# A change to a kernel

A Trainium2 kernel in raw Bass. Each change is traced through the code before it is run; then its result is given, and at the end why.

## The inputs

From the reference program:

~~~python
kernel_name = 'mk_adaln_d1_jaxref_r8_7e6d00'
_drawn_inputs = setup_inputs
def setup_inputs(seed: int=0):
    np.random.seed(seed)
    _w = jnp.asarray
    def _L0_attn_setup():
        import jax, jax.numpy as jnp
        import numpy as np
        B, S, D = (8, 256, 128)
        EPS = 1e-07
        def _loc_weights(steps):
            idx = jnp.arange(steps)
            location = jnp.abs(idx[None, :] - idx[:, None]).astype(jnp.float32)
            lw = 1.0 / (location + EPS) * (location != 0).astype(jnp.float32)
            return lw
        key = jax.random.key(seed)
        kx, kw = jax.random.split(key)
        x = jax.random.normal(kx, (B, S, D), dtype=jnp.float32)
        limit = float(np.sqrt(6.0 / (D + D)))
        W = jax.random.uniform(kw, (D, D), dtype=jnp.float32, minval=-limit, maxval=limit)
        b = jnp.zeros((D,), dtype=jnp.float32)
        return {'x': x, 'W': W, 'b': b}
    _L0_attn_in = _L0_attn_setup()
    def _L0_ffn_setup():
        import jax, jax.numpy as jnp
        import numpy as np
        D_MODEL, D_FF, N_EXPERTS, TOP_K = (128, 512, 8, 2)
        BATCH, SEQ = (2, 256)
        key = jax.random.key(seed)
        ks = jax.random.split(key, 10)
        s = 0.02
        return {'x': jax.random.normal(ks[0], (BATCH, SEQ, D_MODEL), jnp.float32), 'Wg': jax.random.normal(ks[1], (D_MODEL, N_EXPERTS), jnp.float32) * s, 'W1': jax.random.normal(ks[2], (N_EXPERTS, D_MODEL, D_FF), jnp.float32) * s, 'b1': jnp.zeros((N_EXPERTS, D_FF), jnp.float32), 'W2': jax.random.normal(ks[3], (N_EXPERTS, D_FF, D_MODEL), jnp.float32) * s, 'b2': jnp.zeros((N_EXPERTS, D_MODEL), jnp.float32), 'Ws1': jax.random.normal(ks[4], (D_MODEL, D_FF), jnp.float32) * s, 'bs1': jnp.zeros((D_FF,), jnp.float32), 'Ws2': jax.random.normal(ks[5], (D_FF, D_MODEL), jnp.float32) * s, 'bs2': jnp.zeros((D_MODEL,), jnp.float32)}
    _L0_ffn_in = _L0_ffn_setup()
    _L0_c = _w((lambda *s: np.random.randn(*s).astype(np.float32) * 0.05)(8, 128))
    _L0_wmod = _w((lambda *s: np.random.randn(*s).astype(np.float32) * 0.05)(128, 6 * 128) * 128 ** (-0.5))
    _d = {'L0_attn_x': _L0_attn_in['x'], 'L0_attn_W': _L0_attn_in['W'], 'L0_attn_b': _L0_attn_in['b'], 'L0_ffn_Wg': _L0_ffn_in['Wg'], 'L0_ffn_W1': _L0_ffn_in['W1'], 'L0_ffn_b1': _L0_ffn_in['b1'], 'L0_ffn_W2': _L0_ffn_in['W2'], 'L0_ffn_b2': _L0_ffn_in['b2'], 'L0_ffn_Ws1': _L0_ffn_in['Ws1'], 'L0_ffn_bs1': _L0_ffn_in['bs1'], 'L0_ffn_Ws2': _L0_ffn_in['Ws2'], 'L0_ffn_bs2': _L0_ffn_in['bs2'], 'L0_c': _L0_c, 'L0_wmod': _L0_wmod}
    _x0 = _d['L0_attn_x']
    _d['L0_attn_x'] = jax.random.normal(jax.random.fold_in(jax.random.key(seed), 1), (8, 1024, 128), dtype=_x0.dtype)
    del _x0
    return _d
def setup_inputs(seed=0):
    import zlib
    import numpy as np
    out = dict(_drawn_inputs(seed))
    spreads = {'L0_attn_b': (0.0, 0.8),
     'L0_ffn_b1': (0.0, 0.8),
     'L0_ffn_b2': (0.0, 0.462),
     'L0_ffn_bs1': (0.0, 0.8),
     'L0_ffn_bs2': (0.0, 0.336)}
    factors = {'L0_attn_W': 8.0,
     'L0_ffn_Wg': 2.872,
     'L0_ffn_W1': 5.207,
     'L0_ffn_W2': 4.073,
     'L0_ffn_Ws1': 3.706,
     'L0_ffn_Ws2': 2.849}
    for name, (base, spread) in spreads.items():
        noise = np.random.default_rng([zlib.crc32(name.encode()), seed]).standard_normal(out[name].shape)
        drawn = base * np.exp(spread * noise) if base else spread * noise
        out[name] = jnp.asarray(drawn.astype(out[name].dtype))
    for name, factor in factors.items():
        out[name] = (out[name] * factor).astype(out[name].dtype)
    return out
~~~

## The kernel

This version passes the check below. Parts that the changes do not touch are left out, as marked.

~~~python
from contextlib import ExitStack
import numpy as np
import concourse.bass as bass
from concourse import mybir
F32 = mybir.dt.float32
F32R = mybir.dt.float32r
I32 = mybir.dt.int32
U32 = mybir.dt.uint32
ALU = mybir.AluOpType
ACT = mybir.ActivationFunctionType
AX = mybir.AxisListType
P = 128
B, S, D = 8, 1024, 128
G = S // P
T = B * S
E, F = 8, 512
C = F // P
HALVES = 2
PART = C // HALVES
TILE = 512
SMALL = 256
K = TILE // P
REGION = T + SMALL
ROW = D + 2
LARGE_TILES = 24
SMALL_TILES = (2 * T - LARGE_TILES * TILE) // SMALL + E - 1
ROW_TILES = LARGE_TILES + SMALL_TILES
SPARE = E * REGION
X_ROWS = SPARE + SMALL
Z_ROWS = 2 * T
NOWHERE = 2 * Z_ROWS
W2_AT, B1_AT, B2_AT = F, F + C * D, F + C * D + C
PACK = B2_AT + D
MOD = 6 * D
EPS_ATT = 1e-7
EPS_LN = 1e-5
SHARED_TILES = T // TILE
FRONT = 8
RING = 3
CYCLE = 2 * RING
CYCLES = (ROW_TILES + 1) // CYCLE
AHEAD = 3 + (B - 2) // 2
assert LARGE_TILES * TILE <= 2 * T - E * (TILE - 1) + TILE - 1
assert LARGE_TILES == SMALL_TILES + 1 and ROW_TILES + 1 == CYCLES * CYCLE
def rows_of(pos):
    return TILE if pos % 2 == 0 else SMALL
def sent_before(i, pos):
    n = 16 * (TILE + SMALL) // P * i
    return n if pos < RING else n + 16 * rows_of(pos - RING) // P
def sent_in_all(par):
    return sent_before(CYCLES, par) - (16 * rows_of(CYCLE - 1) // P if par == RING - 1 else 0)
def ahead(i, pos, by):
    return (i, pos + by) if pos + by < CYCLE else (i + 1, pos + by - CYCLE)
def loads(i):
    return 16 * (i + 1)
class Chain:
    def __init__(self, eng, sem, start):
        self.eng, self.sem, self.start, self.n = eng, sem, start, 0
    def __call__(self, ins, wait=True):
        ins.then_inc(self.sem, 1)
        self.n += 1
        if wait:
            self.eng.wait_ge(self.sem, self.now())
    def now(self):
        return self.start + self.n
def adaln_moe(nc, x, c_t, wmod, w_att, b_att, wg, packs, out):
    with ExitStack() as ctx:
        def sb(name, shape, dt=F32):
            return ctx.enter_context(nc.sbuf_tensor(name, shape, dt))
        def ps(name, shape):
            return ctx.enter_context(nc.psum_tensor(name, shape, F32))
        def sem(name):
            return ctx.enter_context(nc.semaphore(name))
        rows_x = nc.dram_tensor("rows_x", [X_ROWS, ROW], F32).ap()
        rows_z = nc.dram_tensor("rows_z", [Z_ROWS, D], F32).ap()
        mod_rows = nc.dram_tensor("mod_rows", [B, 5, D], F32).ap()
        ident = sb("ident", [P, P])
        before = sb("before", [P, P])
# ... lines 79 to 92 left out
        w_ring = sb("w_ring", [P, RING * PACK])
        wmod_sb = w_ring[:, 0:MOD]
        mod = sb("mod", [P, B, 5, D])
        mod_col = sb("mod_col", [D, 4, B])
        res = sb("res", [P, B * G, D])
# ... lines 98 to 106 left out
        NORMAL, ROWS = G * (D + 1), G * ROW
# ... lines 108 to 112 left out
        w_exp = [w_ring[:, i * PACK:(i + 1) * PACK] for i in range(RING)]
# ... lines 114 to 171 left out
        hidden = [work[:, i * C * TILE:(i + 1) * C * TILE].rearrange("p (c n) -> p c n", c=C) for i in range(RING)]
        tile_y = [sb(f"tile_y{i}", [P, K, D]) for i in range(RING)]
# ... lines 174 to 177 left out
        yacc = [value[:, 0, :], value[:, 1, :], misc[:, :]]
        xt_ps = value[:, 2, :]
# ... lines 180 to 257 left out
        padded = sem("padded")
        x_loaded = [sem(f"x_loaded{i}") for i in range(CYCLE)]
        w_loaded = [sem(f"w_loaded{i}") for i in range(CYCLE)]
        xt_ps_ready = sem("xt_ps_ready")
        x_hi_ready = sem("x_hi_ready")
        x_split = sem("x_split")
        w_hi_ready = sem("w_hi_ready")
        w_split = sem("w_split")
        tagged = sem("tagged")
        up_ready = sem("up_ready")
        hidden_ready = sem("hidden_ready")
        down_ready = sem("down_ready")
        y_evac = sem("y_evac")
        y_step = sem("y_step")
        y_ready = sem("y_ready")
        y_sent = [sem(f"y_sent{i}") for i in range(RING)]
        z_loaded = [sem(f"z_loaded{i}") for i in range(B)]
        fin_step = sem("fin_step")
        bias_step = sem("bias_step")
        fin_ready = sem("fin_ready")
        stored = sem("stored")
        x_v = x.rearrange("(b p g) d -> p b (g d)", b=B, p=P, g=G)
        out_v = out.rearrange("(b p g) d -> b p (g d)", b=B, p=P, g=G)
        z_v = rows_z.rearrange("(k b p g) d -> b p k (g d)", k=2, b=B, p=P, g=G)
        ROUTE, CHOOSE = 20, 8
        z_at = [h2_t[:, 0:2 * S], h2_t[:, 2 * S:4 * S], work[:, 4 * S:6 * S],
                rows_all[:, 0:2 * S], rows_all[:, 2 * S:4 * S], w_ring[:, 0:2 * S]]
        z_order = [b for i in range(B // 2) for b in (B // 2 + i, i)]
        z_slot = {b: z_at[i % len(z_at)] for i, b in enumerate(z_order)}
        fin_parts = [p for i in range(B // 2 - 1) for p in ((B // 2 + i, 0), (i, None), (B // 2 + i, 1))]
        fin_parts += [(B // 2 - 1, None), (B - 1, 0), (B - 1, 1)]
        block = ctx.enter_context(nc.Block())
        def wait(eng, on, count):
            if not isinstance(count, int) or count > 0:
                eng.wait_ge(on, count)
        def exists(b):
            return not isinstance(b, int) or 0 <= b < B
        def batches(eng, batch):
            for b in range(B):
                batch(b, b % 2)
        def wait_alone(eng, *waits):
            for on, v in waits:
                wait(eng, on, v)
                if not isinstance(v, int):
                    eng.sem_inc(places_passed, 1)
        @block.sync
        def _(sp):
            for b in range(B):
                if b == 1:
                    sp.wait_ge(cond_loaded, 32)
                sp.dma_start(res[:, b * G:(b + 1) * G, :].rearrange("p g d -> p (g d)"), x_v[:, b, :]).then_inc(x_in[min(b, 2)], 16)
            sp.dma_start(w_shared[:, :], packs[E]).then_inc(shared_loaded, 16)
            def load_weights(j, pos):
                e = sp.value_load(table_e[0:1, :, :].rearrange("p m o -> p (m o)")[:, bass.ds(j, 1)], min_val=0, max_val=E - 1)
                sp.dma_start(w_exp[pos][:, :], packs[bass.ds(e, 1), :, :].rearrange("e p n -> (e p) n")).then_inc(w_loaded[pos], 16)
            def load_rows(j, pos):
                n = rows_of(pos)
                r = sp.value_load(table_r[0:1, :, :].rearrange("p m o -> p (m o)")[:, bass.ds(j, 1)], min_val=0, max_val=X_ROWS - n)
                sp.dma_start(tile_x[pos][:, :, :].rearrange("p k r -> p (k r)"),
                             rows_x[bass.ds(r, n), :].rearrange("(p k) r -> p (k r)", p=P)).then_inc(x_loaded[pos], 16)
            sp.wait_ge(const_ready, 1)
            sp.dma_start(rows_x[SPARE:X_ROWS, :].rearrange("(p k) r -> p (k r)", p=P),
                         pad_rows[:, :, :].rearrange("p k r -> p (k r)")).then_inc(padded, 16)
            sp.wait_ge(mod_ready, 1)
            for to, at in ((slice(0, 2), slice(0, 2)), (slice(2, 5), slice(3, 6))):
                sp.dma_start(mod_rows[:, to, :], mod_8[:, at, :]).then_inc(mod_stored, 16)
            sp.wait_ge(mod_stored, 32)
            sp.dma_start(mod[:, :, :, :].rearrange("p b m d -> p (b m d)"),
                         mod_rows.rearrange("(o b) m d -> o (b m d)", o=1).to_broadcast([P, B * 5 * D])).then_inc(mod_loaded, 16)
            sp.wait_ge(counted, 1)
            for e in range(E):
                at = sp.value_load(pad_at[0:1, e:e + 1], min_val=0, max_val=SPARE - SMALL)
                sp.dma_start(rows_x[bass.ds(at, SMALL), :].rearrange("(p k) r -> p (k r)", p=P),
                             pad_rows[:, :, :].rearrange("p k r -> p (k r)")).then_inc(padded, 16)
            sp.wait_ge(table_ready, 1)
            for pos in range(RING):
                load_weights(pos, pos)
            sp.wait_ge(padded, 16 * (E + 1))
            for par in range(2):
                sp.wait_ge(scattered[par], 16 * 2 * G * B // 2)
            for pos in range(RING):
                load_rows(pos, pos)
            for pos in range(RING, CYCLE):
                load_weights(pos, pos)
                load_rows(pos, pos)
            def load(i, pos):
                j = CYCLE * i + pos
                wait_alone(sp, (xt_ps_ready, j - CYCLE + 1), (tagged, j - CYCLE + 1))
                load_rows(j, pos)
                wait_alone(sp, (y_evac, FRONT + j - CYCLE + 1))
                load_weights(j, pos)
            with sp.Fori(1, CYCLES - 1) as i:
                for pos in range(CYCLE):
                    load(i, pos)
            for pos in range(CYCLE - 1):
                load(CYCLES - 1, pos)
            for par in range(RING):
                sp.wait_ge(y_sent[par], sent_in_all(par))
            def load_results(b):
                sp.dma_start(z_slot[b].rearrange("p (k n) -> p k n", k=2), z_v[b]).then_inc(z_loaded[b], 16)
            def store(i):
                b, half = fin_parts[i]
                sp.wait_ge(fin_ready, i + 1)
                at = slice(0, G) if half is None else slice(half * K, half * K + K)
                sp.dma_start(out_v[b, :, at.start * D:at.stop * D],
                             res[:, b * G + at.start:b * G + at.stop, :].rearrange("p g d -> p (g d)")).then_inc(stored, 16)
            for b in z_order[:len(z_at)]:
                load_results(b)
            for i in range(len(fin_parts)):
                store(i)
                if i == 2:
                    for b in z_order[len(z_at):]:
                        load_results(b)
            sp.wait_ge(stored, 16 * len(fin_parts))
        @block.gpsimd
        def _(pool):
            def rstd_1(b0, b1):
                pool.wait_ge(ln1_moments, b1)
                rs = rstd[:, b0 * G:b1 * G]
                nc.gpsimd.tensor_scalar(rs, moments[:, b0 * G:b1 * G, 1], EPS_LN, None, ALU.add).then_inc(ln1_pool_step, b1 - b0)
                pool.wait_ge(ln1_pool_step, b1)
                nc.gpsimd.tensor_tensor(rs, rs, minus_half[:, 0:(b1 - b0) * G], ALU.pow).then_inc(ln1_rstd, b1 - b0)
            step = Chain(pool, const_step, 0)
            nc.gpsimd.iota(lw_from[:, :].rearrange("p (g q) -> p g q", q=P), pattern=[[1, G], [G, P]],
                           base=0, channel_multiplier=-G, allow_small_or_imprecise_dtypes=True).then_inc(distance_ready, 1)
            step(nc.gpsimd.memset(minus_half[:, :], -0.5), wait=False)
            step(nc.gpsimd.memset(ident[:, :], 0.0), wait=False)
# ... lines 385 to 399 left out
            step(nc.gpsimd.iota(expert_no[:, :, :], pattern=[[0, G], [1, E]], base=0, channel_multiplier=0,
                                allow_small_or_imprecise_dtypes=True), wait=False)
            step(nc.gpsimd.iota(token_no[:, :], pattern=[[1, G]], base=0, channel_multiplier=G,
                                allow_small_or_imprecise_dtypes=True), wait=False)
            step(nc.gpsimd.iota(region_at[:, :], pattern=[[REGION, E]], base=0, channel_multiplier=0,
                                allow_small_or_imprecise_dtypes=True), wait=False)
            step(nc.gpsimd.iota(tile_no[:, :, :], pattern=[[1, LARGE_TILES], [0, E]], base=0, channel_multiplier=0,
                                allow_small_or_imprecise_dtypes=True), wait=False)
            step(nc.gpsimd.iota(pad_rows[:, :, D:D + 1].bitcast(I32), pattern=[[0, SMALL // P]], base=NOWHERE, channel_multiplier=0))
            nc.gpsimd.tensor_copy(carry[0:1, :], region_at[0:1, :]).then_inc(const_ready, 1)
            def modulation():
# ... lines 411 to 418 left out
                attention = mod_8[:, 0:2, :]
                nc.gpsimd.tensor_tensor(attention, attention, mod_8[:, 2:3, :].to_broadcast([B, 2, D]), ALU.mult).then_inc(mod_ready, 1)
            def add_shift(b):
                pool.wait_ge(ln1_xhat, b + 1)
                if b == 0:
                    pool.wait_ge(ln1_half, 1)
                    pool.wait_ge(mod_loaded, 16)
                r = res[:, b * G:b * G + G, :]
                nc.gpsimd.tensor_tensor(r, r, mod[:, b:b + 1, 0, :].to_broadcast([P, G, D]), ALU.add).then_inc(shift_added, 1)
            def rstd_2(b):
                pool.wait_ge(ln2_moments, b + 1)
                nc.gpsimd.tensor_scalar(rstd2[:, :], moments2[:, :, 1], EPS_LN, None, ALU.add).then_inc(ln2_pool_step, 1)
                pool.wait_ge(ln2_pool_step, b + 1)
                nc.gpsimd.tensor_tensor(rstd2[:, :], rstd2[:, :], minus_half[:, 0:G], ALU.pow).then_inc(ln2_rstd, 1)
            def scale_rows(b):
                pool.wait_ge(ln2_xhat, b + 1)
                wait(pool, scattered[b % 2], 16 * 2 * G * (b // 2))
                wait(pool, second_rows, b - 1)
                scale = mod[:, b:b + 1, 3, :].to_broadcast([P, G, D])
                nc.gpsimd.tensor_tensor(rows_1[b % 2][:, :, 0:D], xhat2[:, :, :], scale, ALU.mult).then_inc(ln2_mod_step, 1)
            def shift_rows(b):
                pool.wait_ge(ln2_mod_step, b + 1)
                shift_ = mod[:, b:b + 1, 2, :].to_broadcast([P, G, D])
                to = rows_1[b % 2][:, :, 0:D]
                nc.gpsimd.tensor_tensor(to, to, shift_, ALU.add).then_inc(ln2_h, 1)
            def scatter(b, m):
                k, g = m // G, m % G
                nc.gpsimd.indirect_dma_start(rows_x[:, :], bass.IndirectOffsetOnAxis(ap=slot[b % 2][:, k, g:g + 1], axis=0),
                                             (rows_1, rows_2)[k][b % 2][:, g, :], None).then_inc(scattered[b % 2], 16)
            FIRST = 4
            LATE = 2 * G - 2 * (G - FIRST)
            def sends(b, t):
                if t < FIRST:
                    return [(b - 3, 2 * G - LATE + 2 * t + i) for i in range(2)]
                each = 2 if b < B - 1 else 3
                return [(b - 2, each * (t - FIRST) + i) for i in range(each)]
            def send_one(b, m):
                if exists(b):
                    if m == 0:
                        pool.wait_ge(slots_ready, b + 1)
                    if m == G:
                        pool.wait_ge(second_rows, b + 1)
                    scatter(b, m)
            def send_step(b, t, i):
                groups = sends(b, t)
                if i < len(groups):
                    send_one(*groups[i])
# ... lines 466 to 510 left out
            def second_batch(b):
                rstd_2(b - 1)
                scale_rows(b - 1)
                shift_rows(b - 1)
                rstd_1(AHEAD, B)
# ... lines 516 to 564 left out
            def clear_own():
                pool.wait_ge(lw_ready, 1)
                own = lw[:, (G - 1) * P:G * P]
                nc.gpsimd.affine_select(out=own, in_=own, compare_op=ALU.not_equal, fill=0.0,
                                        base=0, pattern=[[-1, P]], channel_multiplier=1).then_inc(lw_cleared, 1)
# ... lines 570 to 574 left out
            def send_next():
                b, m = next(order)
                if m == 0:
                    pool.wait_ge(slots_ready, b + 1)
                if m == G:
                    pool.wait_ge(*((last_second, 1) if b == B - 1 else (second_rows, b + 1)))
                scatter(b, m)
            send_next()
# ... lines 583 to 596 left out
            send_next()
            pool.wait_ge(hidden_ready, 5)
            send_next()
            send_next()
# ... lines 601 to 607 left out
            send_next()
            pool.wait_ge(hidden_ready, 9)
            send_next()
            send_next()
            send_next()
            send_next()
            pool.wait_ge(hidden_ready, 12)
            send_next()
            send_next()
# ... lines 617 to 620 left out
            send_next()
            def send(i, pos, paced=True):
                par, n = pos % RING, FRONT + CYCLE * i + pos
                if rows_of(pos) == TILE:
                    steps = [None, (up_ready, HALVES * (n + 3)), (down_ready, n + 2), (up_ready, HALVES * (n + 4))]
                else:
                    steps = [None, (down_ready, n + 2)]
                wait_alone(pool, (y_ready, CYCLE * i + pos + 1))
                for k in range(rows_of(pos) // P):
                    if paced and steps[k]:
                        on, count = steps[k]
                        wait_alone(pool, (on, count))
                    nc.gpsimd.indirect_dma_start(rows_z[:, :], bass.IndirectOffsetOnAxis(ap=tags[pos][:, k, 0:1].bitcast(I32), axis=0),
                                                 tile_y[par][:, k, :], None, bounds_check=Z_ROWS - 1, oob_is_err=False).then_inc(y_sent[par], 16)
            with pool.Fori(0, CYCLES - 1) as i:
                for pos in range(CYCLE):
                    send(i, pos)
            for pos in range(CYCLE - 1):
                send(CYCLES - 1, pos, paced=(pos < CYCLE - 3))
        @block.scalar
        def _(act):
            act.dma_start(c_sb[:, :], c_t).then_inc(cond_loaded, 16)
            act.dma_start(wmod_sb[:, :], wmod).then_inc(cond_loaded, 16)
            act.dma_start(watt_sb[:, :], w_att).then_inc(small_loaded, 16)
            act.dma_start(batt_sb[:, :], b_att).then_inc(small_loaded, 16)
            act.dma_start(wg_sb[:, :], wg).then_inc(small_loaded, 16)
            def modulation():
                act.wait_ge(mod_ps_ready, 1)
                nc.scalar.activation(mod_8[:, :, :].rearrange("b (h m) d -> b h (m d)", h=2), value[0:B, 0:2, 0:MOD // 2], ACT.Copy).then_inc(mod_evac, 1)
            def normalise(b, g0=0, g1=G):
                if g0 == 0:
                    act.wait_ge(ln1_ready, b + 1)
                    wait(act, value_used, b - 2)
                for g in range(g0, g1):
# ... lines 655 to 659 left out
                elif b == 0:
                    ins.then_inc(ln1_half, 1)
            def transposed(b, par, half, bank=misc[:, :]):
                wait_alone(act, (ht_ps_ready, 2 * b + half + 1))
                at = slice(half * 512, half * 512 + 512)
                nc.scalar.activation(h_f[half], bank, ACT.Identity,
                                     scale=mod_col[:, 2, bass.ds(b, 1)], bias=mod_col[:, 0, bass.ds(b, 1)]).then_inc(ht_ready, 1)
                act.wait_ge(ht_ready, 2 * b + half + 1)
                nc.scalar.activation(h_hi[par][:, at], h_f[half], ACT.Copy).then_inc(h_hi_ready, 1)
            def queries(b, par, half, bank=misc[:, :]):
                act.wait_ge(qt_ps_ready, 2 * b + half + 1)
                nc.scalar.activation(q_hi[par][:, half * 512:half * 512 + 512], bank, ACT.Identity,
                                     bias=batt_sb[:, 0:1]).then_inc(q_hi_ready, 1)
            def weights(b, t):
                act.wait_ge(score_used, G * b + t + 1)
                nc.scalar.activation(prob[:, t % 4, :], prob[:, t % 4, :], ACT.Tanh).then_inc(tanh_done, 1)
                act.wait_ge(tanh_done, G * b + t + 1)
                nc.scalar.activation(prob[:, t % 4, :], prob[:, t % 4, :], ACT.Exp).then_inc(exp_done, 1)
            def second_copy(b):
                act.wait_ge(ln2_h, b + 1)
                nc.scalar.activation(rows_2[b % 2][:, :, 0:D], rows_1[b % 2][:, :, 0:D], ACT.Copy).then_inc(second_rows, 1)
            def stage_h2t(b, half, bank=misc[:, :]):
                act.wait_ge(h2t_ps_ready, 2 * b + half + 1)
                nc.scalar.activation(h2_t[:, b * S + half * 512:b * S + half * 512 + 512], bank, ACT.Identity,
                                     scale=mod_col[:, 3, b:b + 1], bias=mod_col[:, 1, b:b + 1]).then_inc(h2t_staged, 1)
            def gap_exponent(b):
                act.wait_ge(gap_ready, b + 1)
                nc.scalar.activation(gap_e[:, :], gap[:, :], ACT.Exp).then_inc(gap_exp, 1)
# ... lines 688 to 780 left out
            def split_x(n, par, src):
                wait(act, up_ready, HALVES * (n - 1))
                rows = src.shape[-1]
                nc.scalar.activation(xt_hi[par][:, 0:rows], src, ACT.Copy).then_inc(x_hi_ready, 1)
            def split_w(par, w):
                nc.scalar.activation(w1_hi[par], w[:, 0:F], ACT.Copy).then_inc(w_hi_ready, 1)
# ... lines 787 to 794 left out
            def shared_rows(n):
                return h2_t[:, n * TILE:(n + 1) * TILE]
# ... lines 797 to 822 left out
            def expert_w(i, pos):
                act.wait_ge(w_loaded[pos], loads(i))
                act.wait_ge(up_ready, HALVES * (FRONT + CYCLE * i + pos - 1))
                split_w((pos + 1) % 2, w_exp[pos])
            def expert_x(i, pos):
                act.wait_ge(xt_ps_ready, CYCLE * i + pos + 1)
                split_x(FRONT + CYCLE * i + pos, pos % 2, xt_ps[:, 0:rows_of(pos)])
            def expert_relu(i, pos):
                relu(FRONT + CYCLE * i + pos, w_exp[pos], pos % RING, rows_of(pos))
            def expert(i, pos):
                expert_relu(*ahead(i, pos, 1))
                expert_w(*ahead(i, pos, 3))
                expert_x(*ahead(i, pos, 3))
# ... lines 836 to 847 left out
            def last_x(i):
                n = FRONT + ROW_TILES + i
                act.wait_ge(up_ready, HALVES * (n - 1))
                split_x(n, n % 2, shared_rows(FRONT + i))
# ... lines 852 to 862 left out
        def _(dve):
# ... lines 864 to 873 left out
            def moments_1(b):
                moments_of(b, stats, moments[:, b * G:(b + 1) * G, :], ln1_step, ln1_moments,
                           (x_in[min(b, 2)], 16 * (1 if b < 2 else B - 2)))
            def shift_1(b0, b1):
                dve.wait_ge(ln1_rstd, b1)
                nc.vector.scalar_tensor_tensor(out=shift[:, b0 * G:b1 * G], in0=moments[:, b0 * G:b1 * G, 0], scalar=-1.0,
                                               in1=rstd[:, b0 * G:b1 * G], op0=ALU.mult, op1=ALU.mult).then_inc(ln1_ready, b1 - b0)
            def moments_2(b):
                moments_of(b, stats2, moments2, ln2_step, ln2_moments, (att_added, b + 1))
            lw_chain = Chain(dve, lw_step, 0)
            def location_weights(i):
                at = slice(2 * P * i, 2 * P * i + 2 * P)
                nc.vector.reciprocal(lw_from[:, at], lw_from[:, at]).then_inc(lw_ready, 1)
            def silu_rest():
                step = Chain(dve, silu_step, 0)
                dve.wait_ge(silu_exp, 1)
                step(nc.vector.tensor_scalar(silu[:, :], silu[:, :], 1.0, None, ALU.add))
                step(nc.vector.reciprocal(silu[:, :], silu[:, :]))
                nc.vector.tensor_tensor(silu[:, :], silu[:, :], c_sb[:, :], ALU.mult).then_inc(silu_ready, 1)
            def normalise_half():
                dve.wait_ge(ln1_rstd, 1)
                for g in range(G // 2, G):
                    ins = nc.vector.tensor_scalar(normal[0][:, g, 0:D], res[:, g, :], moments[:, g, 0:1], rstd[:, g:g + 1], ALU.subtract, ALU.mult)
                ins.then_inc(ln1_xhat, 1)
            def columns():
                dve.wait_ge(col_ps_ready, 1)
                nc.vector.tensor_copy(mod_col[:, 0:2, :].rearrange("p m b -> p (m b)"), misc[:, 0:2 * B])
                nc.vector.tensor_scalar(mod_col[:, 2:4, :].rearrange("p m b -> p (m b)"), misc[:, 2 * B:4 * B], 1.0, None, ALU.add).then_inc(col_ready, 1)
            def mirror(i):
                dve.wait_ge(mirror_ps_ready, i + 1)
                at = slice((G // 2 - 1) * P, (G - 1) * P) if i == 0 else slice(0, (G // 2 - 1) * P)
                nc.vector.tensor_copy(lw[:, at], misc[:, 0:at.stop - at.start]).then_inc(mirrored, 1)
            def split_h(b, par, half):
                at = slice(half * 512, half * 512 + 512)
                dve.wait_ge(h_hi_ready, 2 * b + half + 1)
                nc.vector.tensor_tensor(h_lo[par][:, at], h_f[half], h_hi[par][:, at].bitcast(F32), ALU.subtract).then_inc(h_split, 1)
            def split_q(b, par, half, bank=misc[:, :]):
                at = slice(half * 512, half * 512 + 512)
                dve.wait_ge(q_hi_ready, 2 * b + half + 1)
                nc.vector.scalar_tensor_tensor(out=q_lo[par][:, at], in0=bank, scalar=batt_sb[:, 0:1], in1=q_hi[par][:, at].bitcast(F32),
                                               op0=ALU.add, op1=ALU.subtract).then_inc(qt_ready, 1)
# ... lines 915 to 956 left out
            def attend(b):
                dve.wait_ge(value_step, G * b + G)
                for i in range(3):
                    n = min(3, G - 3 * i)
                    sums_of = value[:, i, 0:n * (D + 1)].rearrange("p (s d) -> p s d", d=D + 1)
                    ins = nc.vector.tensor_tensor(others[:, 3 * i:3 * i + n, :], sums_of, normal[b % 3][:, 3 * i:3 * i + n, :], ALU.subtract)
                ins.then_inc(value_used, 1)
# ... lines 964 to 975 left out
            def add_attended(b):
                dve.wait_ge(att_scaled, b + 1)
                dve.wait_ge(shift_added, b + 1)
                r = res[:, b * G:b * G + G, :]
                nc.vector.tensor_tensor(r, r, others[:, :, 0:D], ALU.add).then_inc(att_added, 1)
# ... lines 981 to 1009 left out
            def take_ranks(b):
                dve.wait_ge(rank_ps_ready, b + 1)
                rank = misc[:, 0:E].rearrange("p (o e) -> p o e", o=1).to_broadcast([P, G, E])
                nc.vector.tensor_tensor(place[:, :, :], earlier[:, 0:G, :], rank, ALU.add).then_inc(rank_used, 1)
                nc.vector.tensor_tensor(carry[:, :], carry[:, :], earlier[:, G, :], ALU.add).then_inc(carried, 1)
# ... lines 1015 to 1036 left out
            def split_x(n, par, src):
                dve.wait_ge(x_hi_ready, n + 1)
                rows = src.shape[-1]
                nc.vector.tensor_tensor(xt_lo[par][:, 0:rows], src, xt_hi[par][:, 0:rows].bitcast(F32), ALU.subtract).then_inc(x_split, 1)
            def split_w(m, par, w):
                dve.wait_ge(w_hi_ready, m + 1)
                nc.vector.tensor_tensor(w1_lo[par], w[:, 0:F], w1_hi[par].bitcast(F32), ALU.subtract).then_inc(w_split, 1)
# ... lines 1044 to 1149 left out
            def shared_rows(n):
                return h2_t[:, n * TILE:(n + 1) * TILE]
# ... lines 1152 to 1211 left out
            def total_counts():
                dve.wait_ge(total_ps_ready, 1)
                tables(nc.vector.tensor_tensor(count[:, :], misc[:, 0:E], region_at[:, :], ALU.subtract))
                nc.vector.tensor_tensor(pad_at[:, :], count[:, :], region_at[:, :], ALU.add).then_inc(counted, 1)
# ... lines 1216 to 1226 left out
            def small_tiles():
                tiles_up_to(1, rest, SMALL, SMALL - 1)
            def small_table():
                fill_table(1, sums[:, 1, 3, :], SMALL, SPARE).then_inc(table_ready, 1)
# ... lines 1231 to 1263 left out
            def add_bias(b):
                part = past[:, 0:D // E, :].rearrange("p m (o e) -> p o (m e)", o=1)
                step = Chain(dve, bias_step, 2 * (b - FRONT // 2))
                bias = w_shared[:, B2_AT:PACK].rearrange("p (o d) -> p o d", o=1)
                step(nc.vector.tensor_tensor(part, mod[:, b:b + 1, 4, :], bias, ALU.mult))
                r = res[:, b * G:(b + 1) * G, :]
                step(nc.vector.tensor_tensor(r, r, part.to_broadcast([P, G, D]), ALU.add))
            def expert_split(i, pos):
                j = CYCLE * i + pos
                split_w(1 + j, (pos + 1) % 2, w_exp[pos])
                split_x(FRONT + j, pos % 2, xt_ps[:, 0:rows_of(pos)])
            def expert_tags(i, pos):
                nc.vector.tensor_copy(tags[pos][:, :, :], tile_x[pos][:, :, D:ROW]).then_inc(tagged, 1)
            def evacuate_expert(i, pos):
                j, par, groups = CYCLE * i + pos, pos % RING, rows_of(pos) // P
                wait(dve, y_sent[par], sent_before(i, pos))
                dve.wait_ge(down_ready, FRONT + j + 1)
                bias = w_exp[pos][:, B2_AT:PACK].rearrange("p (o d) -> p o d", o=1).to_broadcast([P, groups, D])
                nc.vector.tensor_tensor(tile_y[par][:, 0:groups, :], yacc[par][:, 0:groups * D].rearrange("p (k d) -> p k d", k=groups),
                                        bias, ALU.add).then_inc(y_evac, 1)
            def weigh_expert(i, pos):
                j, par, groups = CYCLE * i + pos, pos % RING, rows_of(pos) // P
                dve.wait_ge(tagged, j + 1)
                dve.wait_ge(y_evac, FRONT + j + 1)
                for k in range(groups):
                    ins = nc.vector.tensor_scalar(tile_y[par][:, k, :], tile_y[par][:, k, :], tags[pos][:, k, 1:2], None, ALU.mult)
                ins.then_inc(y_ready, 1)
            def expert(i, pos):
                expert_split(*ahead(i, pos, 3))
                evacuate_expert(i, pos)
                expert_tags(*ahead(i, pos, 3))
                weigh_expert(i, pos)
# ... lines 1296 to 1300 left out
            expert_split(0, 2)
            expert_tags(0, 2)
            for pos in range(CYCLE):
                expert(0, pos)
                if 0 < pos <= B - FRONT // 2:
                    add_bias(FRONT // 2 - 1 + pos)
            with dve.Fori(1, CYCLES - 1) as i:
                for pos in range(CYCLE):
                    expert(i, pos)
            for pos in range(CYCLE - 4):
                expert(CYCLES - 1, pos)
            def last_x(i):
                n = FRONT + ROW_TILES + i
                split_x(n, n % 2, shared_rows(FRONT + i))
            fin = Chain(dve, fin_step, 0)
            def add_shared(i):
                b, half = divmod(FRONT + i, 2)
                dve.wait_ge(z_loaded[b], 16)
                dve.wait_ge(down_ready, FRONT + ROW_TILES + i + 1)
                z0, z1 = (z_slot[b][:, k * S + half * TILE:k * S + half * TILE + TILE].rearrange("p (g d) -> p g d", d=D) for k in range(2))
                gate = mod[:, b:b + 1, 4, :].to_broadcast([P, K, D])
                r = res[:, b * G + K * half:b * G + K * half + K, :]
                nc.vector.tensor_tensor(z0, yacc[(i + 2) % RING].rearrange("p (k d) -> p k d", k=K), z0, ALU.add).then_inc(y_evac, 1)
                dve.wait_ge(y_evac, FRONT + ROW_TILES + i + 1)
                fin(nc.vector.tensor_tensor(z0, z0, z1, ALU.add))
                fin(nc.vector.tensor_tensor(z0, z0, gate, ALU.mult))
                nc.vector.tensor_tensor(r, r, z0, ALU.add).then_inc(fin_ready, 1)
            def add_front(b):
                dve.wait_ge(z_loaded[b], 16)
                z0, z1 = (z_slot[b][:, k * S:(k + 1) * S].rearrange("p (g d) -> p g d", d=D) for k in range(2))
                gate = mod[:, b:b + 1, 4, :].to_broadcast([P, G, D])
                r = res[:, b * G:b * G + G, :]
                fin(nc.vector.tensor_tensor(z0, z0, z1, ALU.add))
                fin(nc.vector.tensor_tensor(z0, z0, gate, ALU.mult))
                nc.vector.tensor_tensor(r, r, z0, ALU.add).then_inc(fin_ready, 1)
            last = CYCLE - 4
            split_w(1 + ROW_TILES, (1 + ROW_TILES) % 2, w_shared)
            last_x(0)
            evacuate_expert(CYCLES - 1, last)
            weigh_expert(CYCLES - 1, last)
            last_x(1)
            for pos in range(last + 1, CYCLE - 1):
                evacuate_expert(CYCLES - 1, pos)
                weigh_expert(CYCLES - 1, pos)
            def add_last_shared(i):
                b, half = divmod(FRONT + i, 2)
                z0, z1 = (z_slot[b][:, k * S + half * TILE:k * S + half * TILE + TILE].rearrange("p (g d) -> p g d", d=D) for k in range(2))
                gate = mod[:, b:b + 1, 4, :].to_broadcast([P, K, D])
                r = res[:, b * G + K * half:b * G + K * half + K, :]
                fin(nc.vector.tensor_tensor(z0, z0, z1, ALU.add))
                fin(nc.vector.tensor_tensor(z0, z0, gate, ALU.mult))
                fin(nc.vector.tensor_tensor(r, r, z0, ALU.add), wait=False)
                dve.wait_ge(down_ready, FRONT + ROW_TILES + i + 1)
                nc.vector.tensor_tensor(z1, yacc[(i + 2) % RING].rearrange("p (k d) -> p k d", k=K), gate, ALU.mult).then_inc(y_evac, 1)
                dve.wait_ge(y_evac, FRONT + ROW_TILES + i + 1)
                dve.wait_ge(fin_step, fin.now())
                nc.vector.tensor_tensor(r, r, z1, ALU.add).then_inc(fin_ready, 1)
            last_x(2)
            last_x(3)
            last_x(4)
            add_shared(0)
            add_front(0)
            last_x(5)
            add_shared(1)
            add_shared(2)
            last_x(6)
            add_front(1)
            last_x(7)
            add_shared(3)
            add_shared(4)
            add_front(2)
            add_shared(5)
            add_front(3)
            add_shared(6)
            add_last_shared(7)
        @block.tensor
        def _(pe):
            def columns():
                pe.wait_ge(cond_loaded, 32)
                pe.wait_ge(silu_ready, 1)
                for i, m in enumerate((0, 3, 1, 4)):
                    ins = nc.tensor.matmul(misc[:, i * B:(i + 1) * B], wmod_sb[:, m * D:(m + 1) * D], silu[:, :], start=True, stop=True)
                ins.then_inc(col_ps_ready, 1)
            def misc_rows(src, half, bank=misc):
                for k in range(4):
                    ins = nc.tensor.transpose(bank[:, k * P:(k + 1) * P], src[:, 4 * half + k, 0:D], ident[:, :])
                return ins
            def transpose_h(b, half, bank=misc):
                if b == 0 and not half:
                    pe.wait_ge(ln1_half, 1)
                else:
                    pe.wait_ge(ln1_xhat, b + 1)
                if half and bank is misc:
                    pe.wait_ge(ht_ready, 2 * b + 1)
                if exists(b - 3):
                    pe.wait_ge(rank_used if half else logits_ready, b - 2)
                misc_rows(normal[b % 3], half, bank).then_inc(ht_ps_ready, 1)
            def product(out, left, right):
                (a_hi, a_lo), (b_hi, b_lo) = left, right
                nc.tensor.matmul(out, a_lo, b_hi, start=True, stop=False)
                nc.tensor.matmul(out, a_hi, b_lo, start=False, stop=False)
                return nc.tensor.matmul(out, a_hi, b_hi, start=False, stop=True)
            def queries(b, par, half, bank=misc):
                pe.wait_ge(h_split, 2 * b + 1 + half)
                if bank is misc:
                    pe.wait_ge(ht_ready if not half else qt_ready, 2 * b + 2 - half)
                at = slice(half * 512, half * 512 + 512)
                product(bank[:, :], (watt_hi[:, :], watt_lo[:, :]), (h_hi[par][:, at], h_lo[par][:, at])).then_inc(qt_ps_ready, 1)
            def scores(b, par, t):
                if t == 0:
# ... lines 1411 to 1426 left out
            def transpose_h2(b, half, bank=misc, rows=xhat2):
                pe.wait_ge(ln2_xhat, b + 1)
                if half and bank is misc:
                    pe.wait_ge(h2t_staged, 2 * b + 1)
                misc_rows(rows, half, bank).then_inc(h2t_ps_ready, 1)
            def gate_logits(b):
                pe.wait_ge(h2t_staged, 2 * b + 2)
                for g in range(G):
                    ins = nc.tensor.matmul(misc[:, g * E:(g + 1) * E], h2_t[:, b * S + g * P:b * S + (g + 1) * P], wg_sb[:, :], start=True, stop=True)
                ins.then_inc(logits_ps_ready, 1)
            def ranks(b):
                pe.wait_ge(chosen_ready, b + 1)
                nc.tensor.matmul(misc[:, 0:E], before[:, :], earlier[:, G, :], start=True, stop=False)
                nc.tensor.matmul(misc[:, 0:E], ones[:, :], carry[:, :], start=False, stop=True).then_inc(rank_ps_ready, 1)
# ... lines 1441 to 1555 left out
            def modulation():
                for half in range(2):
                    ins = nc.tensor.matmul(value[0:B, half, 0:MOD // 2], silu[:, :], wmod_sb[:, half * (MOD // 2):(half + 1) * (MOD // 2)], start=True, stop=True)
                ins.then_inc(mod_ps_ready, 1)
# ... lines 1560 to 1570 left out
            def up(n, m, x_par, w_par, rows=TILE, first=False):
                pe.wait_ge(w_split, m + 1)
                pe.wait_ge(x_split, n + 1)
                for c in range(C):
                    if not first and c % PART == 0:
                        pe.wait_ge(hidden_ready, HALVES * (n - 1) + c // PART + 1)
                    at = slice(c * P, (c + 1) * P)
                    ins = product(score[:, c, 0:rows], (w1_hi[w_par][:, at], w1_lo[w_par][:, at]),
                                  (xt_hi[x_par][:, 0:rows], xt_lo[x_par][:, 0:rows]))
                    if c % PART == PART - 1:
                        ins.then_inc(up_ready, 1)
            def down(n, w, par, rows=TILE, first=False, part=None, banks=2):
                part = par if part is None else part
                if not first:
                    pe.wait_ge(y_evac, n + 1 - banks)
                for c in range(C):
                    if c % PART == 0:
                        pe.wait_ge(hidden_ready, HALVES * n + c // PART + 1)
                    for k in range(rows // P):
                        ins = nc.tensor.matmul(yacc[par][:, k * D:(k + 1) * D], hidden[part][:, c, k * P:(k + 1) * P],
                                               w[:, W2_AT + c * D:W2_AT + (c + 1) * D],
                                               start=(c == 0 and k == 0), stop=(c == C - 1), skip_group_check=True)
                ins.then_inc(down_ready, 1)
            def shared_up(n):
                up(n, 0, n % 2, 0, first=(n == 0))
            def shared_down(n):
                down(n, w_shared, n % 2, first=(n < 2))
            def total_ranks():
                pe.wait_ge(carried, B)
                nc.tensor.matmul(misc[:, 0:E], ones[:, :], carry[:, :], start=True, stop=True).then_inc(total_ps_ready, 1)
# ... lines 1601 to 1629 left out
            def transpose_rows(i, pos, first=False):
                pe.wait_ge(x_loaded[pos], loads(i))
                if not first:
                    pe.wait_ge(x_split, FRONT + CYCLE * i + pos)
                for k in range(rows_of(pos) // P):
                    ins = nc.tensor.transpose(xt_ps[:, k * P:(k + 1) * P], tile_x[pos][:, k, 0:D], ident[:, :])
                ins.then_inc(xt_ps_ready, 1)
            def expert_up(i, pos):
                j = CYCLE * i + pos
                up(FRONT + j, 1 + j, pos % 2, (pos + 1) % 2, rows_of(pos))
            def expert_down(i, pos):
                down(FRONT + CYCLE * i + pos, w_exp[pos], pos % RING, rows_of(pos))
            def expert(i, pos):
                expert_up(*ahead(i, pos, 1))
                transpose_rows(*ahead(i, pos, 3))
                expert_down(i, pos)
            transpose_rows(0, 0, True)
            shared_down(FRONT - 1)
            transpose_rows(0, 1)
            expert_up(0, 0)
            transpose_rows(0, 2)
            with pe.Fori(0, CYCLES - 1) as i:
                for pos in range(CYCLE):
                    expert(i, pos)
            for pos in range(CYCLE - 4):
                expert(CYCLES - 1, pos)
            for pos in range(CYCLE - 4, CYCLE - 2):
                expert_up(CYCLES - 1, pos + 1)
                expert_down(CYCLES - 1, pos)
            def last_up(i):
                n = FRONT + ROW_TILES + i
                up(n, 1 + ROW_TILES, n % 2, (1 + ROW_TILES) % 2)
            def last_down(i):
                down(FRONT + ROW_TILES + i, w_shared, (i + 2) % RING, part=i % 2, banks=3)
            pe.wait_ge(h2t_staged, 2 * B)
            last_up(0)
            expert_down(CYCLES - 1, CYCLE - 2)
            for i in range(SHARED_TILES - FRONT):
                if i + 1 < SHARED_TILES - FRONT:
                    last_up(i + 1)
                last_down(i)
def kernel(**inputs):
    from concourse import bacc
    from concourse.bass_utils import run_bass_kernel_spmd
    a = {k.removeprefix("L0_"): np.asarray(v) for k, v in inputs.items()}
    def chunks(w):
        return w.reshape(C, P, D).transpose(1, 0, 2).reshape(P, C * D)
    def pack(w1, b1, w2, b2):
        return np.concatenate([w1, chunks(w2), b1.reshape(C, P).T, np.broadcast_to(b2, (P, D))], axis=1)
    packs = [pack(a["ffn_W1"][e], a["ffn_b1"][e], a["ffn_W2"][e], a["ffn_b2"][e]) for e in range(E)]
    packs.append(pack(a["ffn_Ws1"], a["ffn_bs1"], a["ffn_Ws2"], a["ffn_bs2"]))
    arrays = {
# ... lines 1682 to 1686 left out
    args = [nc.dram_tensor(k, v.shape, mybir.dt.from_np(v.dtype), kind="ExternalInput").ap() for k, v in arrays.items()]
    args.append(nc.dram_tensor("out", (T, D), F32, kind="ExternalOutput").ap())
# ... lines 1689 to 1692 left out
~~~

## The check

Each version is built for the chip and then run in the instruction-level simulator with its race detector on. The run must end, and the outputs must be finite and agree with the reference within bounds. A version can fail by a data race, a semaphore race, a deadlock, NaN or inf, wrong values, a read of memory that it has not written, or a refusal by the build. The simulator fills memory that was never written with NaN and refuses most reads of bytes that still belong to an earlier tile.

## Change 1, to the kernel above

~~~diff
--- before.py
+++ after.py
@@ -270,6 +270,9 @@
         y_evac = sem("y_evac")
         y_step = sem("y_step")
         y_ready = sem("y_ready")
+        half_ready = sem("half_ready")
+        half_evac = sem("half_evac")
+        quarter_scaled = sem("quarter_scaled")
         y_sent = [sem(f"y_sent{i}") for i in range(RING)]
         z_loaded = [sem(f"z_loaded{i}") for i in range(B)]
         fin_step = sem("fin_step")
@@ -353,15 +356,18 @@
                 load(CYCLES - 1, pos)
             for par in range(RING):
                 sp.wait_ge(y_sent[par], sent_in_all(par))
-            def load_results(b):
-                sp.dma_start(z_slot[b].rearrange("p (k n) -> p k n", k=2), z_v[b]).then_inc(z_loaded[b], 16)
+            def load_results(b, n0=0, n1=S):
+                sp.dma_start(z_slot[b].rearrange("p (k n) -> p k n", k=2)[:, :, n0:n1], z_v[b][:, :, n0:n1]).then_inc(z_loaded[b], 16)
             def store(i):
                 b, half = fin_parts[i]
                 sp.wait_ge(fin_ready, i + 1)
                 at = slice(0, G) if half is None else slice(half * K, half * K + K)
                 sp.dma_start(out_v[b, :, at.start * D:at.stop * D],
                              res[:, b * G + at.start:b * G + at.stop, :].rearrange("p g d -> p (g d)")).then_inc(stored, 16)
-            for b in z_order[:len(z_at)]:
+            load_results(z_order[0], 0, TILE)
+            load_results(z_order[1])
+            load_results(z_order[0], TILE, S)
+            for b in z_order[2:len(z_at)]:
                 load_results(b)
             for i in range(len(fin_parts)):
                 store(i)
@@ -635,8 +641,16 @@
             with pool.Fori(0, CYCLES - 1) as i:
                 for pos in range(CYCLE):
                     send(i, pos)
-            for pos in range(CYCLE - 1):
-                send(CYCLES - 1, pos, paced=(pos < CYCLE - 3))
+            for pos in range(CYCLE - 2):
+                send(CYCLES - 1, pos, paced=(pos < CYCLE - 4))
+            par = (CYCLE - 2) % RING
+            for k in range(TILE // P):
+                if k < TILE // P - 1:
+                    pool.wait_ge(quarter_scaled, k + 1)
+                else:
+                    pool.wait_ge(y_ready, ROW_TILES)
+                nc.gpsimd.indirect_dma_start(rows_z[:, :], bass.IndirectOffsetOnAxis(ap=tags[CYCLE - 2][:, k, 0:1].bitcast(I32), axis=0),
+                                             tile_y[par][:, k, :], None, bounds_check=Z_ROWS - 1, oob_is_err=False).then_inc(y_sent[par], 16)
         @block.scalar
         def _(act):
             act.dma_start(c_sb[:, :], c_t).then_inc(cond_loaded, 16)
@@ -1313,9 +1327,41 @@
                 n = FRONT + ROW_TILES + i
                 split_x(n, n % 2, shared_rows(FRONT + i))
             fin = Chain(dve, fin_step, 0)
+            def last_expert():
+                pos, j = CYCLE - 2, ROW_TILES - 1
+                par = pos % RING
+                bias = w_exp[pos][:, B2_AT:PACK].rearrange("p (o d) -> p o d", o=1).to_broadcast([P, 2, D])
+                dve.wait_ge(y_sent[par], sent_before(CYCLES - 1, pos))
+                dve.wait_ge(tagged, j + 1)
+                for half, bank in enumerate((yacc[par], xt_ps)):
+                    dve.wait_ge(*((down_ready, FRONT + j + 1) if half else (half_ready, 1)))
+                    evac = nc.vector.tensor_tensor(tile_y[par][:, 2 * half:2 * half + 2, :],
+                                                   bank[:, 0:2 * D].rearrange("p (k d) -> p k d", k=2), bias, ALU.add)
+                    evac.then_inc(y_evac if half else half_evac, 1)
+                    dve.wait_ge(*((y_evac, FRONT + j + 1) if half else (half_evac, 1)))
+                    for k in (2 * half, 2 * half + 1):
+                        scaled = nc.vector.tensor_scalar(tile_y[par][:, k, :], tile_y[par][:, k, :], tags[pos][:, k, 1:2], None, ALU.mult)
+                        scaled.then_inc(y_ready if k == K - 1 else quarter_scaled, 1)
+            def shared_into_result(i):
+                b, half = divmod(FRONT + i, 2)
+                y = w_ring[:, RING * PACK - TILE:RING * PACK].rearrange("p (k d) -> p k d", k=K)
+                r = res[:, b * G + K * half:b * G + K * half + K, :]
+                dve.wait_ge(down_ready, FRONT + ROW_TILES + i + 1)
+                nc.vector.tensor_tensor(y, yacc[(i + 2) % RING].rearrange("p (k d) -> p k d", k=K),
+                                        mod[:, b:b + 1, 4, :].to_broadcast([P, K, D]), ALU.mult).then_inc(y_evac, 1)
+                dve.wait_ge(y_evac, FRONT + ROW_TILES + i + 1)
+                fin(nc.vector.tensor_tensor(r, r, y, ALU.add), wait=False)
+            def rows_into_result(i):
+                b, half = divmod(FRONT + i, 2)
+                z0, z1 = (z_slot[b][:, k * S + half * TILE:k * S + half * TILE + TILE].rearrange("p (g d) -> p g d", d=D) for k in range(2))
+                r = res[:, b * G + K * half:b * G + K * half + K, :]
+                dve.wait_ge(z_loaded[b], 16)
+                fin(nc.vector.tensor_tensor(z0, z0, z1, ALU.add))
+                fin(nc.vector.tensor_tensor(z0, z0, mod[:, b:b + 1, 4, :].to_broadcast([P, K, D]), ALU.mult))
+                nc.vector.tensor_tensor(r, r, z0, ALU.add).then_inc(fin_ready, 1)
             def add_shared(i):
                 b, half = divmod(FRONT + i, 2)
-                dve.wait_ge(z_loaded[b], 16)
+                dve.wait_ge(z_loaded[b], 32 if b == z_order[0] else 16)
                 dve.wait_ge(down_ready, FRONT + ROW_TILES + i + 1)
                 z0, z1 = (z_slot[b][:, k * S + half * TILE:k * S + half * TILE + TILE].rearrange("p (g d) -> p g d", d=D) for k in range(2))
                 gate = mod[:, b:b + 1, 4, :].to_broadcast([P, K, D])
@@ -1339,9 +1385,9 @@
             evacuate_expert(CYCLES - 1, last)
             weigh_expert(CYCLES - 1, last)
             last_x(1)
-            for pos in range(last + 1, CYCLE - 1):
-                evacuate_expert(CYCLES - 1, pos)
-                weigh_expert(CYCLES - 1, pos)
+            evacuate_expert(CYCLES - 1, last + 1)
+            weigh_expert(CYCLES - 1, last + 1)
+            last_expert()
             def add_last_shared(i):
                 b, half = divmod(FRONT + i, 2)
                 z0, z1 = (z_slot[b][:, k * S + half * TILE:k * S + half * TILE + TILE].rearrange("p (g d) -> p g d", d=D) for k in range(2))
@@ -1357,8 +1403,9 @@
                 nc.vector.tensor_tensor(r, r, z1, ALU.add).then_inc(fin_ready, 1)
             last_x(2)
             last_x(3)
+            shared_into_result(0)
             last_x(4)
-            add_shared(0)
+            rows_into_result(0)
             add_front(0)
             last_x(5)
             add_shared(1)
@@ -1656,6 +1703,19 @@
             for pos in range(CYCLE - 4, CYCLE - 2):
                 expert_up(CYCLES - 1, pos + 1)
                 expert_down(CYCLES - 1, pos)
+            def last_expert_down():
+                n, pos = FRONT + ROW_TILES - 1, CYCLE - 2
+                par = pos % RING
+                pe.wait_ge(y_evac, n - 1)
+                pe.wait_ge(hidden_ready, HALVES * (n + 1))
+                for half, bank in enumerate((yacc[par], xt_ps)):
+                    for c in range(C):
+                        for k in range(2):
+                            at = (2 * half + k) * P
+                            ins = nc.tensor.matmul(bank[:, k * D:(k + 1) * D], hidden[par][:, c, at:at + P],
+                                                   w_exp[pos][:, W2_AT + c * D:W2_AT + (c + 1) * D],
+                                                   start=(c == 0 and k == 0), stop=(c == C - 1), skip_group_check=True)
+                    ins.then_inc(down_ready if half else half_ready, 1)
             def last_up(i):
                 n = FRONT + ROW_TILES + i
                 up(n, 1 + ROW_TILES, n % 2, (1 + ROW_TILES) % 2)
@@ -1663,7 +1723,7 @@
                 down(FRONT + ROW_TILES + i, w_shared, (i + 2) % RING, part=i % 2, banks=3)
             pe.wait_ge(h2t_staged, 2 * B)
             last_up(0)
-            expert_down(CYCLES - 1, CYCLE - 2)
+            last_expert_down()
             for i in range(SHARED_TILES - FRONT):
                 if i + 1 < SHARED_TILES - FRONT:
                     last_up(i + 1)
~~~

### Trace

1. The diff, hunk by hunk.
- Three new semaphores: `half_ready`, `half_evac`, `quarter_scaled`.
- sync: `load_results(b, n0, n1)` takes a column range. Batch `z_order[0]` is loaded by two DMAs, 0:512 and 512:1024, both adding 16 to the same `z_loaded[b]`, with batch `z_order[1]` between them.
- gpsimd: the last tile (7,4) is sent quarter by quarter on `quarter_scaled`, then `y_ready`. The unpaced range moves to pos 2 and 3.
- vector: adds `last_expert`, `shared_into_result(0)` (scratch in `w_ring`) and `rows_into_result(0)`. `add_shared` waits for 32 on `z_order[0]`.
- vector order: these replace the last evacuate/weigh pair and `add_shared(0)`.
- tensor: `last_expert_down` writes its halves to `yacc[1]` and `xt_ps`.

2. Constants. SMALL_TILES = (16384-12288)/256+7 = 23, ROW_TILES = 47, CYCLES = 8. The last tile is (7,4): j = 46, n = 54, par = 4 % 3 = 1, 512 rows. `yacc[1]` is `value[:,1,:]` and `xt_ps` is `value[:,2,:]`, each a bank of its own.

3. Is `xt_ps` free when PE writes the second half? The last transposes into it are `transpose_rows(7,4)`. `expert_up(7,4)` waits `x_split` ≥ 55, so the DVE read for n = 54 is complete. That DVE read itself waited `x_hi_ready` ≥ 55, so the ACT read is complete too. `expert_up(7,4)` precedes `last_expert_down` on PE. No later printed transpose uses the bank; this closes.

4. Is `yacc[1]` free? PE waits `y_evac` ≥ n-1 = 53, and its previous user is n = 51, covered. `hidden_ready` ≥ 110 covers both halves of n = 54. Each bank opens with start at c = 0, k = 0 only, and the k = 1 columns then find clear bits and overwrite, as the Trainium skill's PSUM page describes. The two groups lie in different banks.

5. Do later PE writes meet DVE reads? `last_down(0)` uses `yacc[2]` and waits 53; its previous user is n = 52. `last_down(1)` uses `yacc[0]` and waits 54, covering n = 53. `last_down(2)` uses `yacc[1]` and waits 55, which the second-half evacuation of n = 54 supplies. DVE had already waited `half_evac` before that evacuation, so the first-half read is complete as well. No gap here.

6. DVE counts. First half: `half_ready` 1, evacuate into groups 0:2, `half_evac` 1, then two scalings raise `quarter_scaled` to 1 and 2. Second half: `down_ready` 55, `y_evac` 55, group 2 raises `quarter_scaled` to 3, group 3 raises `y_ready` to 47. gpsimd waits 1, 2, 3, then 47, matching. All increments of `quarter_scaled` come from DVE, in its order. Each `tensor_tensor` has one PSUM input and one SBUF input, which is legal.

7. Is `tile_y[1]` free of earlier sends? DVE waits `sent_before(7,4)` = 96*7 + 16*2 = 704, the full total of all par-1 sends before tile (7,4). The four new sends depend on later scalings, so they cannot help meet 704. The final total is 704+64 = 768. `sent_in_all(1)` = 16*6*8 = 768. They agree.

8. The scratch `y` is `w_ring[:, 2956:3468]`, inside `w_exp[2]` (2312:3468). Its last users are tile (7,2): relu and down, both finished before `down_ready` ≥ 53, and the DVE bias read in `evacuate_expert(7,2)`, followed by a `y_evac` wait. The results DMA into `w_ring` covers 0:2048 only. It does not overlap. `y` is written by the multiply and read after `y_evac` ≥ 56.

9. Could `shared_into_result(0)` before `last_x(4)` deadlock? It needs `down_ready` 56, which is `last_down(0)`, placed after `last_up(1)`. That needs `x_split` 57, given by `last_x(1)`, already issued. It also needs `hidden_ready` 112 from relu of n = 55. ACT's exact tail is left out, but its `last_x(4)` (n = 59) waits `up_ready` 116, meaning up(57) is finished, which itself needs relu of n = 55 and 56. So that relu cannot sit behind ACT's `last_x(4)`, and no cycle appears.

10. `rows_into_result(0)`: b = 4, half 0. z0 and z1 are the columns 0:512 of the two k planes, which the first partial load writes. The residual `r` was updated with `wait=False`, but the two later `fin` waits use the cumulative count, so the first add is complete before the last one. `fin_ready` becomes 1 for `fin_parts[0]` = (4, 0). Correct.

11. What does its wait prove? The lines are `dve.wait_ge(z_loaded[b], 16)` against these on sync:
`load_results(z_order[0], 0, TILE)`, `load_results(z_order[1])`, `load_results(z_order[0], TILE, S)`.
The first and third both add 16 to `z_loaded[4]`, and no wait on sync stands between them. Both can be in flight, and the semaphore can climb to 32. The threshold 16 is below that total.

12. Could queue order save it? The Trainium skill's DMA page says a DMA's 16 is made of separate increments per engine, completion is not FIFO per issuing engine, and two DMAs in flight on one semaphore can meet a threshold with each other's increments. Example: 12 engines finish load one and 4 of them already finish load three; the value is 16 while four engines of load one still have data outstanding. DVE would then read z0 and z1 in `h2_t` before all of it landed. The DMA on batch 0 between them uses another semaphore and orders nothing.

13. Does any other DVE wait close this? Before `rows_into_result(0)` DVE waits `down_ready` 56, `y_evac` 56 and the `x_split` inputs, all from engines that know nothing of the loads. Sync's next wait is `fin_ready` 1, which comes after this very read. Nothing holds back the third load until the first is consumed. By contrast `add_shared(1)` waits 32, the full total, and is sound. Batches 0, 5, 1, 6, 2, 7, 3 have one load each.

14. Do the surrounding counts elsewhere tolerate such a partial wait? `x_in[2]` is waited on for the full 16*6, `padded` for 16*9, and `w_loaded[pos]` has at most one new load outstanding against each waited value. The wait in step 11 is the only one printed that lies below a total with both contributors free to run.

15. Weighing. PSUM reuse, `tile_y`, scratch and the vector counts all hold. The fault is the wait for 16 on `z_loaded[4]`, which increments of two unordered DMAs can meet. It is present on every schedule as an ambiguity of the semaphore. The consequent stale read depends on timing; the race detector should name the semaphore first. The forecast is a semaphore race.

Verdict before the run: it fails with a semaphore race (chance of passing: 6 in 100).

### Result

The version failed with a semaphore race.

~~~text
SemaphoreRace: DVE (I-4336) waits for semaphore $216 z_loaded4 >= 16, which can be met by SP (I-787) (incremented it to 16) and also by SP (I-789) (incremented it to 32): on hardware the wait may pass after either.
~~~

## Trying a fix

Step 11 found this fault: the DVE wait for `z_loaded4` at 16 is the one in `rows_into_result(0)`, and SP's I-787 and I-789 are the two half loads of batch 4. Each half needs its own semaphore, so that 16 names one DMA.

~~~diff
--- before.py
+++ after.py
@@ -276,4 +276,5 @@
         y_sent = [sem(f"y_sent{i}") for i in range(RING)]
         z_loaded = [sem(f"z_loaded{i}") for i in range(B)]
+        z_first_loaded = sem("z_first_loaded")
         fin_step = sem("fin_step")
         bias_step = sem("bias_step")
@@ -357,6 +358,7 @@
             for par in range(RING):
                 sp.wait_ge(y_sent[par], sent_in_all(par))
-            def load_results(b, n0=0, n1=S):
-                sp.dma_start(z_slot[b].rearrange("p (k n) -> p k n", k=2)[:, :, n0:n1], z_v[b][:, :, n0:n1]).then_inc(z_loaded[b], 16)
+            def load_results(b, n0=0, n1=S, on=None):
+                on = z_loaded[b] if on is None else on
+                sp.dma_start(z_slot[b].rearrange("p (k n) -> p k n", k=2)[:, :, n0:n1], z_v[b][:, :, n0:n1]).then_inc(on, 16)
             def store(i):
                 b, half = fin_parts[i]
@@ -365,5 +367,5 @@
                 sp.dma_start(out_v[b, :, at.start * D:at.stop * D],
                              res[:, b * G + at.start:b * G + at.stop, :].rearrange("p g d -> p (g d)")).then_inc(stored, 16)
-            load_results(z_order[0], 0, TILE)
+            load_results(z_order[0], 0, TILE, z_first_loaded)
             load_results(z_order[1])
             load_results(z_order[0], TILE, S)
@@ -1356,5 +1358,5 @@
                 z0, z1 = (z_slot[b][:, k * S + half * TILE:k * S + half * TILE + TILE].rearrange("p (g d) -> p g d", d=D) for k in range(2))
                 r = res[:, b * G + K * half:b * G + K * half + K, :]
-                dve.wait_ge(z_loaded[b], 16)
+                dve.wait_ge(z_first_loaded, 16)
                 fin(nc.vector.tensor_tensor(z0, z0, z1, ALU.add))
                 fin(nc.vector.tensor_tensor(z0, z0, mod[:, b:b + 1, 4, :].to_broadcast([P, K, D]), ALU.mult))
@@ -1362,5 +1364,5 @@
             def add_shared(i):
                 b, half = divmod(FRONT + i, 2)
-                dve.wait_ge(z_loaded[b], 32 if b == z_order[0] else 16)
+                dve.wait_ge(z_loaded[b], 16)
                 dve.wait_ge(down_ready, FRONT + ROW_TILES + i + 1)
                 z0, z1 = (z_slot[b][:, k * S + half * TILE:k * S + half * TILE + TILE].rearrange("p (g d) -> p g d", d=D) for k in range(2))
~~~

`z_first_loaded` receives only the load of columns 0:512, and `z_loaded[4]` only that of 512:1024, so each wait for 16 is a full total. `add_shared(1)` reads only the second half. The slot's reuse by batch 7 follows `fin_ready` 3, after both waits. One more semaphore is taken, and there is room for it. The main risk is a second fault in the split last tile that the first one hid. Chance of passing: 88 in 100.

The patched version passed the check.

The pass confirms that with the first half on `z_first_loaded` and the second alone on `z_loaded[4]`, each wait names one load; the patched version was not run on a chip. It cures the fault and adds no order between the loads: both halves may still be in flight, and the split last tile stays. It gives up one more semaphore. The feared second fault did not show.

## Why change 1 failed

The rule is in the message: a wait must not be one that increments from either of two unordered DMAs can meet. The Trainium skill's DMA page gives the hardware side: a later DMA's increments can fill the count while an earlier one has not fully landed. By that page a chip could be harmed too: DVE could add stale bytes from `h2_t`. That harm was not run. Before the change each batch had one load on its own semaphore.

The trace in hindsight. The forecast was right. Step 11 decided it by setting the wait for 16 against two loads that total 32. Step 12 supplied the hardware mechanism with a sound count, 12 + 4 = 16, and step 13 showed that no other wait closes it. Recounted: `sent_before(7,4)` is 672 + 32 = 704, the par-1 total is 768, and the scratch starts at 3468 - 512 = 2956. Step 9 rested partly on ACT's left-out tail, and said so. The patched version keeps the PSUM reuse, the scratch in `w_ring` and the quarter sends, so its pass settles those doubts for the checker only.

To carry over. When one DMA load is split into two on the same semaphore, check every wait below the new total: unless the second load is held back until that wait has passed, or until the full count of the first load has arrived, the partial count does not say which load landed.
